# A change to a kernel

A Trainium2 kernel in raw Bass. Each change is traced through the code before it is run; then its result is given, and at the end why.

## The inputs

From the reference program:

~~~python
kernel_name = 'mk_xattn_ffn_d4_seqx_r8_a59b2f'
~~~

The reference program's inputs, by name, type and shape:

~~~text
x: float32 [32, 128, 128]
ctx_1024: float32 [32, 128, 128]
L0_xattn_Wg: float32 [128, 8]
L0_xattn_bg: float32 [8]
L0_xattn_W1: float32 [8, 128, 512]
L0_xattn_b1: float32 [8, 512]
L0_xattn_W2: float32 [8, 512, 128]
L0_xattn_b2: float32 [8, 128]
L0_ffn_centroids: float32 [8, 128]
L0_ffn_routing_bias: float32 [8]
L0_ffn_Wfc_r: float32 [8, 512, 128]
L0_ffn_Wproj_r: float32 [8, 128, 512]
L0_ffn_Wfc_sh: float32 [2, 512, 128]
L0_ffn_Wproj_sh: float32 [2, 128, 512]
L1_xattn_Wq: float32 [128, 128]
L1_xattn_bq: float32 [128]
L1_xattn_Wk: float32 [128, 128]
L1_xattn_bk: float32 [128]
L1_xattn_Wv: float32 [128, 128]
L1_xattn_bv: float32 [128]
L1_xattn_Wo: float32 [128, 128]
L1_xattn_bo: float32 [128]
L1_ffn_gate_w: float32 [8, 128]
L1_ffn_fc1_w: float32 [8, 512, 128]
L1_ffn_fc1_b: float32 [8, 1, 512]
L1_ffn_fc2_w: float32 [8, 512, 128]
L1_ffn_fc2_b: float32 [8, 1, 128]
L2_xattn_w_concat: float32 [128, 128]
L2_ffn_weight: float32 [128, 128]
L2_ffn_bias: float32 [128]
L3_xattn_Wq: float32 [16, 128, 8]
L3_xattn_Wk: float32 [16, 128, 8]
L3_xattn_Wv: float32 [16, 128, 8]
L3_xattn_Wo: float32 [128, 128]
L3_ffn_router_w: float32 [32, 128]
L3_ffn_router_bias: float32 [32]
L3_ffn_gate_w: float32 [32, 128, 128]
L3_ffn_up_w: float32 [32, 128, 128]
L3_ffn_down_w: float32 [32, 128, 128]
L3_ffn_sgate_w: float32 [512, 128]
L3_ffn_sup_w: float32 [512, 128]
L3_ffn_sdown_w: float32 [128, 512]
~~~

## The kernel

This version passes the check below. Parts that the changes do not touch are left out, as marked.

~~~python
from contextlib import ExitStack
import numpy as np
import concourse.bass as bass
from concourse import mybir
F32 = mybir.dt.float32
F32R = mybir.dt.float32r
BF16 = mybir.dt.bfloat16
F16 = mybir.dt.float16
FP8 = mybir.dt.float8e4
U32 = mybir.dt.uint32
I32 = mybir.dt.int32
ALU = mybir.AluOpType
ACT = mybir.ActivationFunctionType
AX = mybir.AxisListType
D = 128
TILES = 32
N = TILES * D
CH = 512
CHUNKS = N // CH
TPC = CH // D
PAIRS = CHUNKS // 2
EPS = 1e-5
EP = 40
MAXE = 36
HEADS = 16
HD = D // HEADS
PIECES = 3
GROUPS = HEADS // 4
OCT = 8
HR = D // OCT
# ... lines 31 to 36 left out
        self.sem, self.base, self.per, self.slots = sem, base, per, slots
        self.credit = per * slots
    def done(self, i):
        return i * self.per + (self.base + self.per * (1 + self.slots))
    def free(self, i):
        return i * self.per + (self.base + self.per)
class Chain:
    def __init__(self, sem):
        self.sem, self.count = sem, 0
    def __call__(self, eng, instruction):
        self.count += 1
        instruction.then_inc(self.sem, 1)
        eng.wait_ge(self.sem, self.count)
class Core:
    def __init__(self, nc, ctx):
        self.nc, self.ctx, self.counters, self.chains, self.idle = nc, ctx, {}, {}, {}
        self.passed = ctx.enter_context(nc.semaphore("s_passed"))
    def sb(self, name, shape, dt=F32, ctx=None):
        return (ctx or self.ctx).enter_context(self.nc.sbuf_tensor(name, shape, dt))
    def ps(self, name, ctx, shape=(128, CH), dt=F32):
        return ctx.enter_context(self.nc.psum_tensor(name, list(shape), dt))
    def counter(self, name, items, per=1, slots=2):
        if name not in self.counters:
            made = sum(n not in SOFTWARE for n in (*self.counters, *self.idle))
            if name not in self.idle and (name in SOFTWARE or made < SEMAPHORES):
                self.idle[name] = [self.ctx.enter_context(self.nc.semaphore(f"s_{name}")), 0]
            old = name if name in self.idle else next(n for n in self.idle if n not in SOFTWARE)
            self.counters[name] = self.idle.pop(old)
        sem, base = self.counters[name]
        self.counters[name][1] += (items + slots) * per
        return Counter(sem, base, per, slots)
# ... lines 68 to 70 left out
    def chain(self, name):
        if name not in self.chains:
            self.chains[name] = Chain(self.ctx.enter_context(self.nc.semaphore(f"s_{name}")))
        return self.chains[name]
def cols(i, n=CH):
    return bass.ds(i * n, n)
# ... lines 77 to 82 left out
def setup_phase(k, x, ctxT, router_w, router_b, logits, turned_bias):
    nc = k.nc
    with ExitStack() as here:
        stage = k.sb("ctx_stage", [128, CHUNKS, CH], F32, here)
        wr = k.sb("router_w", [D, 8], F32, here)
        br = k.sb("router_b", [128, 8], F32, here)
        bst = k.sb("first_bst", [128, TILES, 6], F32, here)
        agg = k.sb("first_agg", [128, TILES, 2], F32, here)
        std, rstd, shift = (k.sb(f"first_{w}", [128, TILES], F32, here) for w in ("std", "rstd", "shift"))
        ps = [k.ps(f"ps_logit{u}", here) for u in range(2)]
        loaded = k.counter("loaded", 2, 16, slots=0)
        arrived = [k.counter(f"arrived{c}", 1, 16, slots=0) for c in range(CHUNKS)]
        x_in = [k.counter(f"tokens_in{c}", 1, 16, slots=0) for c in range(CHUNKS)]
        high = k.counter("high", CHUNKS, slots=0)
        scored = k.counter("scored", CHUNKS, slots=0)
        kept = k.counter("kept", CHUNKS, slots=0)
        stats = k.counter("stats", CHUNKS, slots=0)
        merged = k.counter("merged", CHUNKS, slots=0)
        rooted = k.counter("rooted", CHUNKS, slots=0)
        inverted = k.counter("inverted", CHUNKS, slots=0)
        placed = k.counter("shifted", CHUNKS, slots=0)
        eps_ready = k.counter("eps_ready", 1, slots=0)
        made = k.chain("constants")
# ... lines 106 to 108 left out
        def _(sp):
            sp.dma_start(wr[:], router_w).then_inc(loaded.sem, 16)
            sp.dma_start(br[:], router_b.partition_broadcast(128)).then_inc(loaded.sem, 16)
# ... lines 112 to 118 left out
            zeros = k.xn[:].rearrange("p s n -> p (s n)").bitcast(F32)
# ... lines 120 to 127 left out
        def _(pool):
            pool.memset(k.eps[:], EPS).then_inc(eps_ready.sem, 1)
            pool.memset(k.xn[:].rearrange("p s n -> p (s n)")[:, :BLANK // 128 * DW].bitcast(F32), 0.0) \
                .then_inc(cleared.sem, 1)
            made(pool, pool.memset(k.rows[:, :, D:], 0.0))
            made(pool, pool.iota(k.slot[:], [[D, TPC]], base=0, channel_multiplier=1,
                                 allow_small_or_imprecise_dtypes=True))
            made(pool, pool.memset(k.ident[:], 0.0))
            made(pool, pool.affine_select(out=k.ident[:], in_=k.ident[:], compare_op=ALU.not_equal, fill=1.0,
                                          base=0, pattern=[[-1, D]], channel_multiplier=1))
        @block.scalar
        def _(act):
            nc.scalar.preload_act_table_set("sqrt_and_others")
            act.wait_ge(eps_ready.sem, eps_ready.done(0))
            for c in range(CHUNKS + 1):
                if c < CHUNKS:
                    part = cols(c, TPC)
                    act.wait_ge(merged.sem, merged.done(c))
                    act.activation(std[:, part], agg[:, part, 1], ACT.Sqrt, bias=k.eps[:]).then_inc(rooted.sem, 1)
                if c >= 1:
                    act.wait_ge(placed.sem, placed.done(c - 1))
                    for i in range((c - 1) * TPC, c * TPC):
                        act.activation(k.rows[:, i, :D], k.X[:, cols(i, D)], ACT.Identity, bias=shift[:, i:i + 1],
                                       scale=rstd[:, i:i + 1])
        @block.vector
        def _(dve):
            def place(c):
                part = cols(c, TPC)
                dve.wait_ge(rooted.sem, rooted.done(c))
                dve.reciprocal(rstd[:, part], std[:, part]).then_inc(inverted.sem, 1)
                dve.wait_ge(inverted.sem, inverted.done(c))
                dve.scalar_tensor_tensor(shift[:, part], agg[:, part, 0], -1.0, rstd[:, part], ALU.mult, ALU.mult) \
                    .then_inc(placed.sem, 1)
            dve.wait_ge(loaded.sem, loaded.done(1))
            for c in range(CHUNKS):
                dve.wait_ge(x_in[c].sem, x_in[c].done(0))
                for i in range(c * TPC, c * TPC + TPC):
                    done = dve.bn_stats(bst[:, i], k.X[:, cols(i, D)])
                done.then_inc(stats.sem, 1)
                dve.wait_ge(arrived[c].sem, arrived[c].done(0))
                hi, lo = (k.context[:, cols(c, TPC), part, :] for part in range(2))
                tok = stage[:, c].rearrange("p (t q) -> p t q", q=D)
                dve.tensor_copy(hi, tok).then_inc(high.sem, 1)
                dve.wait_ge(stats.sem, stats.done(c))
                for i in range(c * TPC, c * TPC + TPC):
                    done = dve.bn_aggr(agg[:, i], bst[:, i])
                done.then_inc(merged.sem, 1)
                dve.wait_ge(high.sem, high.done(c))
                dve.tensor_tensor(lo, tok, hi.bitcast(F32), ALU.subtract)
                dve.wait_ge(scored.sem, scored.done(c))
                dve.tensor_tensor(
                    logits[:, cols(c, TPC * 8)].rearrange("p (t e) -> p t e", e=8),
                    ps[c % 2][:, :TPC * 8].rearrange("p (t e) -> p t e", e=8),
                    br[:].unsqueeze(1).to_broadcast([128, TPC, 8]), ALU.add).then_inc(kept.sem, 1)
                if c >= 1:
                    place(c - 1)
            place(CHUNKS - 1)
        @block.tensor
        def _(pe):
            pe.wait_ge(loaded.sem, loaded.done(1))
            for c in range(CHUNKS):
                pe.wait_ge(arrived[c].sem, arrived[c].done(0))
                if c >= 2:
                    pe.wait_ge(kept.sem, kept.done(c - 2))
                for t in range(TPC):
                    last = pe.matmul(ps[c % 2][:, 8 * t:8 * t + 8], stage[:, c, D * t:D * t + D], wr[:],
                                     start=True, stop=True, skip_group_check=True)
# ... lines 195 to 468 stand in the diff
DW = D + PAY
BLANK = 9 * CH
BLANKS = 3
IN_ROWS = 4 * BLANK
LAST_E = 32
LAST_TILES = 96
LAST_BLANK = 8 * CH
LAST_BLANKS = 6
ROUND = 1.5 * 2.0 ** 30
CUT = 63
OUT_ROWS = TOP * N + 95 * 256
def send_rows(k, pool, rows, count, sem):
    for i in range(TILES):
        for j in range(count):
            pool.indirect_dma_start(k.in_rows[:], bass.IndirectOffsetOnAxis(ap=k.sent_to[:, j, i:i + 1], axis=0),
                                    rows[:, i], None).then_inc(sem, 16)
def route_phase(k, name, E, top, logits, rule, blocks, size=CH, bias=None, cap=None):
    nc = k.nc
    W = TILES * E
    L = TILES * (top if cap else 1)
    PARTS = N // size
    sort = E > 8
    tpb = size // D
    with ExitStack() as here:
        work = k.sb(f"{name}_work", [128, W], F32, here)
        val = k.sb(f"{name}_val", [128, W], F32, here)
        eq = k.sb(f"{name}_eq", [128, W], F32, here)
        picks = k.sb(f"{name}_picks", [128, top, W], F32, here)
        best8 = k.sb(f"{name}_best8", [128, TILES, 8], F32, here) if sort else None
        which8 = k.sb(f"{name}_which8", [128, TILES, 8], U32, here) if sort else None
        tops = k.sb(f"{name}_tops", [128, top, TILES], F32, here)
        rev = k.sb(f"{name}_rev", [128, E], F32, here)
        red = k.sb(f"{name}_red", [128, TILES], F32, here)
        before = k.sb(f"{name}_before", [128, 128], BF16, here)
# ... lines 503 to 523 left out
        ps_in = [k.ps(f"{name}_ps_in{b}", here) for b in range(banks)]
        ps_all = [k.ps(f"{name}_ps_all{b}", here) for b in range(banks)]
        ps_tab = k.ps(f"{name}_ps_tab", here)
        br = k.sb(f"{name}_br", [128, E], F32, here) if bias is not None else None
        loaded = k.counter("loaded", 1, 16) if bias is not None else None
        curves = 2 if rule == "sigmoid" else 1 if rule == "logits" else 1
        shifted = k.counter("shifted", curves)
        curved = k.counter("curved", curves)
        const = k.chain("constants")
        link = k.chain("dve_steps")
# ... lines 534 to 543 left out
        if bias is not None:
            @block.sync
            def _(sp):
                sp.nop().then_inc(loaded.sem, loaded.credit)
                sp.dma_start(br[:], bias.partition_broadcast(128)).then_inc(loaded.sem, 16)
                sp.wait_ge(loaded.sem, loaded.done(0))
        @block.gpsimd
        def _(pool):
            pool.nop().then_inc(ready.sem, ready.credit)
# ... lines 553 to 560 left out
            const(pool, pool.iota(k.rows[:, :, D:D + top], [[top * D, TILES], [1, top]], base=0,
# ... lines 562 to 570 left out
            pool.nop().then_inc(ready.sem, 1)
        @block.scalar
        def _(act):
            act.nop().then_inc(curved.sem, curved.credit)
            act.wait_ge(shifted.sem, shifted.done(0))
            if rule == "sigmoid":
                act.activation(val[:], logits[:], ACT.Sigmoid)
                act.activation(work[:], eq[:], ACT.Sigmoid).then_inc(curved.sem, 1)
                act.wait_ge(shifted.sem, shifted.done(1))
# ... lines 580 to 585 left out
        def _(pe):
            pe.nop().then_inc(counted.sem, counted.credit)
# ... lines 588 to 603 left out
        def _(dve):
            for s in (shifted, masks_ready):
                dve.nop().then_inc(s.sem, s.credit)
            if bias is not None:
                dve.wait_ge(loaded.sem, loaded.done(0))
            if rule == "sigmoid":
                dve.tensor_tensor(v3(eq[:]), v3(logits[:]),
                                              br[:].unsqueeze(1).to_broadcast([128, TILES, E]), ALU.add) \
                                                  .then_inc(shifted.sem, 1)
# ... lines 613 to 731 left out
def moe_phase(k, name, kind, E, top, blocks, w_dram, bias=None, shared=0, fixed=0):
# ... lines 733 to 746 left out
    with ExitStack() as here:
# ... lines 748 to 758 left out
        if shared:
# ... lines 760 to 766 left out
            high = k.counter("shared_high", shared, slots=0)
            low = k.counter("shared_low", shared, slots=0)
# ... lines 769 to 780 left out
        placed = k.counter("rows_placed", blocks, slots=0)
        link = k.chain("dve_steps")
        turned = k.counter("x_turned", blocks, slots=0)
        kept = k.counter("x_kept", blocks, slots=0)
# ... lines 785 to 792 left out
        def _(sp):
# ... lines 794 to 831 left out
        def _(pool):
# ... lines 833 to 844 left out
        def _(pe):
# ... lines 846 to 927 left out
        def _(act):
# ... lines 929 to 961 left out
        def _(dve):
# ... lines 963 to 997 left out
            def place(b):
                row = xr[:, b % ROWS_IN]
                mine = slice(b * TPB, b * TPB + TPB)
                dve.wait_ge(x_in[b % ROWS_IN].sem, x_in[b % ROWS_IN].done(b // ROWS_IN))
                if b > 0:
                    dve.wait_ge(placed.sem, placed.done(b - 1))
                link(dve, dve.scalar_tensor_tensor(home[:], row[:, :, D + 4], k.expert_at[:, b:b + 1], row[:, :, D],
                                                   ALU.not_equal, ALU.add))
                dve.copy_predicated(k.ids[:, mine], k.used[:, mine], home[:]).then_inc(placed.sem, 1)
# ... lines 1007 to 1025 left out
def gated_phase(k, name, E, top, w_dram, shared, choice, out):
# ... lines 1027 to 1029 left out
    HALF = TILES // 2
    NT = LAST_TILES
    NP = NT // 2
# ... lines 1033 to 1036 left out
    XIN, YOUT, GOT = 6, 4, 4 * TPC
    HROWS = HALF * top
    with ExitStack() as here:
# ... lines 1040 to 1056 left out
        got = [choice.rows[v // TPC][:, v % TPC] for v in range(GOT)]
        last_norm = choice.last
        psa = [k.ps(f"{name}_psa{u}", here, (128, 2 * CH)) for u in range(2)]
        psb = [k.ps(f"{name}_psb{u}", here, (128, 2 * CH)) for u in range(2)]
# ... lines 1061 to 1065 left out
        link = k.chain("dve_steps")
# ... lines 1067 to 1083 left out
        turned = k.counter("x_turned", 2 * NP, slots=0)
        kept = k.counter("x_kept", 2 * NP, slots=0)
# ... lines 1086 to 1090 left out
        last = k.counter("pair_second", 2 * NP, slots=0)
        ykept = k.counter("pair_rows", 2 * NP, slots=0)
        gathered = [k.counter(f"rows_back{v}", 2 * HALF * top // GOT, 32, slots=0) for v in range(GOT // 2)]
        weighed = k.counter("row_weighed", 2 * HALF * top, slots=0)
# ... lines 1095 to 1107 left out
        def _(sp):
# ... lines 1109 to 1134 left out
        def _(pool):
# ... lines 1136 to 1155 left out
        def _(pe):
# ... lines 1157 to 1193 left out
            def expert_places(n):
                _, found = nc.values_load_multi_w_load_instructions(
# ... lines 1196 to 1198 left out
            def one(p, stage):
# ... lines 1200 to 1224 left out
                else:
# ... lines 1226 to 1228 left out
                    for u, n in enumerate(tiles):
                        done = pe.matmul(psr[p % 2][:, cols(u, D)], ht[:, p % 2, cols(u, D)],
                                         wres[:, UP:][:, bass.ds(expert.pop(n), D)], start=True, stop=True,
                                         skip_group_check=True)
# ... lines 1233 to 1445 left out
    scale = float(np.float32(1.0) / np.float32(np.sqrt(np.float32(HD))))
# ... lines 1447 to 1453 left out
        ring = k.sb(f"{name}_ring", [128, 2, GROUPS, 4, 2 * D], F32R, here)
# ... lines 1455 to 1480 left out
        n_loads = (5 if stable else 1) + (3 if project else 0)
        loaded = k.counter("loaded", n_loads, 16)
# ... lines 1483 to 1499 left out
        shift = k.counter("shift", (GROUPS - stable) * TILES)
# ... lines 1501 to 1615 left out
            def split(i, u, q):
                c, n, m = chunk(i, u), i * 8 + (4 * u + q), i * 4 + (2 * u + q)
                out, ready, free = (mov, mov_ready, mov_out) if q == 0 else (flat, stat_ready, stat_out)
                pool.wait_ge(piece_out.sem, piece_out.done(n))
                pool.sem_inc(k.passed, 1)
                pool.wait_ge(free.sem, free.free(c))
                pool.sem_inc(k.passed, 1)
                pool.tensor_copy(out[:, 0], ptmp).then_inc(tmp_high.sem, 1)
                pool.wait_ge(tmp_high.sem, tmp_high.done(m))
                pool.tensor_tensor(out[:, 1], ptmp, out[:, 0].bitcast(F32), ALU.subtract).then_inc(ready.sem, 1)
# ... lines 1626 to 1790 left out
            def take(i, j):
                act.wait_ge(oturned.sem, oturned.done(batch(i, j)))
                act.wait_ge(oproj.sem, oproj.free(batch(i, j)))
                act.activation(ot[:, j % 2], psr[:, :D], ACT.Copy).then_inc(otaken.sem, 1)
# ... lines 1795 to 1888 left out
            def normalise(i, j):
                n = batch(i, j)
                dve.wait_ge(rawturned.sem, rawturned.done(n))
                o = psr[:, 2 * D:].rearrange("p (h v) -> p h v", v=HR)
                dve.wait_ge(onorm.sem, onorm.free(n))
                dve.reciprocal(rs[:, j % 2], o[:, :, HD]).then_inc(inverse.sem, 1)
                dve.wait_ge(inverse.sem, inverse.done(n))
                dve.wait_ge(oturned.sem, oturned.free(n))
                dve.tensor_tensor(ost[:, j % 2].rearrange("p (h d) -> p h d", d=HD), o[:, :, :HD],
                                            spread(rs[:, j % 2], HD), ALU.mult).then_inc(onorm.sem, 1)
# ... lines 1899 to 1929 left out
        self.shift = k.sb(f"{name}_shift", [128, 2, TPC], F32, ctx) if by_act else None
        self.placed = k.counter(f"{name}_shifted", CHUNKS, slots=0) if by_act else None
        self.bst, self.agg = small("bst", 6), small("agg", 2)
        self.root, self.log, self.var, self.fix, self.rstd = (small(w) for w in ("root", "log", "var", "fix", "rstd"))
        self.stats = k.counter(f"{name}_stats", tiles, slots=0)
        self.merged = k.counter(f"{name}_merged", tiles, slots=0)
        self.logged = k.counter(f"{name}_logged", CHUNKS, slots=0)
        self.rooted = k.counter(f"{name}_rooted", CHUNKS, slots=0)
        self.steps = 6 if by_act else 5
        self.refined = k.counter(f"{name}_refined", self.steps * CHUNKS, slots=0)
        self.normed = k.counter(f"{name}_normed", CHUNKS, slots=0)
        self.turned = k.counter(f"{name}_turned", CHUNKS, slots=0)
    def statistics(self, dve, c, first, count):
        for t in range(first, first + count):
            if c >= 2:
                dve.wait_ge(self.merged.sem, self.merged.done((c - 2) * TPC + t))
            dve.bn_stats(self.bst[:, c % 2, t], self.k.X[:, cols(c * TPC + t, D)]).then_inc(self.stats.sem, 1)
        dve.wait_ge(self.stats.sem, self.stats.done(c * TPC + first + count - 1))
        if c >= 2 and first == 0:
            dve.wait_ge(self.normed.sem, self.normed.done(c - 2))
        for t in range(first, first + count):
            dve.bn_aggr(self.agg[:, c % 2, t], self.bst[:, c % 2, t]).then_inc(self.merged.sem, 1)
# ... lines 1952 to 1984 left out
    def scale(self, act, c):
        u = c % 2
        act.wait_ge(self.placed.sem, self.placed.done(c))
        if c >= 1:
            act.wait_ge(self.turned.sem, self.turned.done(c - 1))
        for t in range(TPC):
            last = act.activation(self.xhat[:, t], self.k.X[:, cols(c * TPC + t, D)], ACT.Identity,
                                  bias=self.shift[:, u, t:t + 1], scale=self.rstd[:, u, t:t + 1])
        last.then_inc(self.normed.sem, 1)
# ... lines 1994 to 2001 left out
        self.bst, self.agg, self.root, self.log = earlier.bst, earlier.agg, earlier.root, earlier.log
        self.var, self.fix, self.rstd = earlier.var, earlier.fix, earlier.rstd
        self.shift = shift
        self.steps = 6
        self.placed = k.counter("nd_shifted", CHUNKS, slots=0)
        self.stats = k.counter("nd_stats", TILES, slots=0)
        self.merged = k.counter("nd_merged", TILES, slots=0)
        self.logged = k.counter("nd_logged", CHUNKS, slots=0)
        self.rooted = k.counter("nd_rooted", CHUNKS, slots=0)
        self.refined = k.counter("nd_refined", self.steps * CHUNKS, slots=0)
        self.normed = k.counter("nd_normed", CHUNKS, slots=0)
        self.turned = k.counter("nd_turned", CHUNKS, slots=0)
    def statistics(self, dve, c, first, count):
        if c == 0 and first == 0:
            dve.wait_ge(self.earlier.merged.sem, self.earlier.merged.done(TILES - 1))
            dve.wait_ge(self.earlier.normed.sem, self.earlier.normed.done(CHUNKS - 1))
        ChunkNorm.statistics(self, dve, c, first, count)
# ... lines 2019 to 2022 left out
    def scale(self, act, c):
        u = c % 2
        act.wait_ge(self.placed.sem, self.placed.done(c))
        if c >= 4:
            act.wait_ge(self.sent[c % 4].sem, self.sent[c % 4].done(TPC * TOP - 1))
            act.wait_ge(self.turned.sem, self.turned.done(c - 4))
        for t in range(TPC):
            last = act.activation(self.places[c % 4][:, t], self.k.X[:, cols(c * TPC + t, D)], ACT.Identity,
                                  bias=self.shift[:, u, t:t + 1], scale=self.rstd[:, u, t:t + 1])
        last.then_inc(self.normed.sem, 1)
# ... lines 2033 to 2044 left out
    def take(self, words):
        self.at += words
        return self.area[:, self.at - words:self.at]
# ... lines 2048 to 2050 left out
        E = LAST_E
        self.k, self.E = k, E
        kept = Kept(k.kept)
        k.got = kept.take(2 * TPC * 2 * D).rearrange("p (s t d) -> p s t d", s=2, t=TPC)
# ... lines 2055 to 2058 left out
        self.rows = [wide[:, :CH].rearrange("p (t d) -> p t d", d=D), wide[:, CH:].rearrange("p (t d) -> p t d", d=D),
                     k.xh4, flat.rearrange("p (t d) -> p t d", d=D)]
        self.small = kept.take(D)
        self.wr, self.br, self.rev = (kept.take(E) for _ in range(3))
# ... lines 2063 to 2071 left out
        self.shift = kept.take(2 * TPC).rearrange("p (u t) -> p u t", t=TPC)
# ... lines 2073 to 2075 left out
        self.scored = self.small
# ... lines 2077 to 2087 left out
        self.link = k.chain("dve_steps")
        self.sent = [k.counter(f"y_out{v}", 2 * TPC * TOP, 16, slots=0) for v in range(4)]
        self.last = LastNorm(k, self.shift, self.rows, self.sent, earlier)
        self.router_in = k.counter("router_in", 2, 16, slots=0)
        self.ready = k.counter("choice_ready", 1, slots=0)
        self.columns = k.counter("columns_kept", CHUNKS, slots=0)
        self.routed = k.counter("logits", CHUNKS, slots=0)
        self.logits_kept = k.counter("logits_kept", CHUNKS, slots=0)
        self.shifted = k.counter("shifted", CHUNKS, slots=0)
# ... lines 2097 to 2099 left out
        self.placed = k.counter("rows_placed", CHUNKS, slots=0)
# ... lines 2101 to 2107 left out
        made, E = self.k.chain("constants"), self.E
# ... lines 2109 to 2116 left out
        k, last = self.k, self.last
# ... lines 2118 to 2127 left out
        E = self.E
# ... lines 2129 to 2155 left out
        k, E, link, last, by_tile, every_tile = self.k, self.E, self.link, self.last, self.by_tile, self.every_tile
# ... lines 2157 to 2219 left out
        for first, shift, slots in ((0, 44, (3, 4)), (2, 46, (2, 3))):
# ... lines 2221 to 2242 left out
    scale = float(np.float32(1.0) / np.float32(np.sqrt(np.float32(HD))))
# ... lines 2244 to 2246 left out
    SLOTS = 3
# ... lines 2248 to 2254 left out
        ring = k.sb(f"{name}_ring", [128, SLOTS, GROUPS, 4, 2 * D], F32R, here)
        k.kept = k.sb("kept", [128, Choice.WORDS], F32, here)
# ... lines 2257 to 2267 left out
        got = k.got
        x8 = choice.small.bitcast(FP8)
        x16, o16 = k.xo16[:, 0], k.xo16[:, 1]
        wq = k.sb(f"{name}_wq", [D, D], F16, here)
        bq = k.sb(f"{name}_bq", [128, D], F32, here)
# ... lines 2273 to 2275 left out
        wf, step = k.scratch[:, :D], k.scratch[:, D:2 * D]
# ... lines 2277 to 2288 left out
        before = ChunkNorm(k, "na", None, xh4, kept=choice.norm_area)
        middle = ChunkNorm(k, "nb", here, xh5, by_act=True)
        after = ChunkNorm(k, "nc", here, xh6)
        loaded = k.counter("loaded", 7, 16, slots=0)
        brought = [k.counter(f"brought{u}", PAIRS, 16, slots=0) for u in range(2)]
# ... lines 2294 to 2303 left out
        wquant = k.counter("wquant", 1, slots=0)
# ... lines 2305 to 2314 left out
        rounded = k.counter("rounded", CHUNKS, slots=0)
# ... lines 2316 to 2340 left out
        link = k.chain("dve_steps")
        choice.begin_counting(before)
        last = choice.last
# ... lines 2344 to 2488 left out
            def add_returned(c, first):
                m = 2 * (c - 2) + first // 2
                if first == 0:
                    pool.wait_ge(brought[c % 2].sem, brought[c % 2].done(c // 2))
                for j in range(2):
                    for t in range(first, first + 2):
                        i = c * TPC + t
                        row = got[:, c % 2, t, cols(j, D)]
                        last = pool.tensor_scalar(row, row, k.gates[:, j, i:i + 1], None, ALU.mult)
                last.then_inc(weighed_rows.sem, 1)
                pool.wait_ge(weighed_rows.sem, weighed_rows.done(m))
                x = k.X[:, cols(2 * c + first // 2, 2 * D)].rearrange("p (t d) -> p t d", d=D)
                for j in range(2):
                    pool.tensor_tensor(x, x, got[:, c % 2, first:first + 2, cols(j, D)], ALU.add) \
                        .then_inc(added_rows.sem, 1)
                    if j == 0:
                        pool.wait_ge(added_rows.sem, added_rows.done(2 * m))
# ... lines 2506 to 2790 left out
            def take(n):
                act.wait_ge(oturned.sem, oturned.done(n))
                if n >= 2:
                    act.wait_ge(oproj.sem, oproj.done(n - 2))
                act.activation(ot[:, n % 2], psr[:, :D], ACT.Copy).then_inc(otaken.sem, 1)
# ... lines 2796 to 2874 left out
            def normalise(n):
                dve.wait_ge(rawturned.sem, rawturned.done(n))
                o = psr[:, 2 * D:].rearrange("p (h v) -> p h v", v=HR)
                if n >= 2:
                    dve.wait_ge(onorm.sem, onorm.done(n - 2))
                dve.reciprocal(rs[:, n % 2], o[:, :, HD]).then_inc(inverse.sem, 1)
                dve.wait_ge(inverse.sem, inverse.done(n))
                if n >= 2:
                    dve.wait_ge(oturned.sem, oturned.done(n - 2))
                dve.tensor_tensor(ost[:, n % 2].rearrange("p (h d) -> p h d", d=HD), o[:, :, :HD],
                                  spread(rs[:, n % 2], HD), ALU.mult).then_inc(onorm.sem, 1)
# ... lines 2886 to 2981 left out
        k.X = k.sb("X", [128, N])
        k.rows = k.sb("Y", [128, TILES, DW])
        k.Y = k.rows[:].rearrange("p t w -> p (t w)")[:, :N]
        with ExitStack() as same:
            k.columns = k.sb("columns", [128, 2, N], F32, same)
        k.xn = k.sb("xn", [128, 2, N], F32R)
        k.ident = k.sb("ident", [D, D])
        k.sent_to = k.sb("sent_to", [128, TOP, TILES], U32)
        k.gates = k.sb("gates", [128, TOP, TILES])
# ... lines 2991 to 2995 left out
        k.eps = k.sb("eps", [128, 1])
# ... lines 2997 to 3094 left out
    got = np.asarray(result.results[0]["out_x"])
    return np.ascontiguousarray(got.reshape(D, TILES, D).transpose(1, 0, 2))
~~~

## The check

Each version is built for the chip and then run in the instruction-level simulator with its race detector on. The run must end, and the outputs must be finite and agree with the reference within bounds. A version can fail by a data race, a semaphore race, a deadlock, NaN or inf, wrong values, a read of memory that it has not written, or a refusal by the build. The simulator fills memory that was never written with NaN and refuses most reads of bytes that still belong to an earlier tile. The race detector takes semaphore waits and drains, with what follows from them, as order. Queue order serves between TensorE's matmuls and transposes, except in the row-tile case below; on another engine it does not order a compute instruction's write after an earlier compute instruction's read, whatever the distance. It also counts as data races, when nothing orders them, two engines on one PSUM bank and 32-partition quadrant, reads included; two matmuls from different row tiles of one tiling mode into one bank and quadrant; and two Pool instructions in which different Q7 cores both read or both write the same 16 partitions, the cores being counted from each operand's start partition. A wait on an engine's compute instruction covers its earlier compute instructions. Most reads of SBUF or PSUM bytes last written under another tensor's name are refused, padding included.

## Change 1, to the kernel above

~~~diff
--- before.py
+++ after.py
@@ -195,274 +195,169 @@
                 last.then_inc(scored.sem, 1)
 def returned_rows(k, c, count):
     return k.out_rows[c * CH * count:(c + 1) * CH * count].rearrange("(t p j) d -> p t (j d)", p=D, j=count)
-def add_rows(k, dve, got, brought, weighed, c, count):
-    for m in range(TPC * count):
-        j, t = divmod(m, TPC)
-        n, i = c * TPC * count + m, c * TPC + t
-        if m == 0:
-            dve.wait_ge(brought.sem, brought.done(c // 2))
-        if j > 0:
-            dve.wait_ge(weighed.sem, weighed.done(n - TPC))
-        dve.scalar_tensor_tensor(k.X[:, cols(i, D)], got[:, t, cols(j, D)], k.gates[:, j, i:i + 1],
-                                 k.X[:, cols(i, D)], ALU.mult, ALU.add).then_inc(weighed.sem, 1)
-def norm_phase(k, name, add_y=False, routed=0, add_xn=False, router=None, quant=None, rows=False, columns=True):
+def norm_phase(k, name, routed=0, add_xn=False, router=None, rows=False, columns=True):
     nc = k.nc
-    turns = bool(columns or router or quant)
+    SLOTS = 4
     with ExitStack() as here:
-        ystage = k.sb(f"{name}_ystage", [128, 2, CH], F32, here) if add_y else None
-        got = k.sb(f"{name}_got", [128, 2, TPC, routed * D], F32, here) if routed else None
-        bst = k.sb(f"{name}_bst", [128, 2, TPC, 6], F32, here)
-        agg = k.sb(f"{name}_agg", [128, 2, TPC, 2], F32, here)
-        mv = k.sb(f"{name}_mv", [128, TILES * 2], F32, here)
-        var = k.sb(f"{name}_var", [128, TILES], F32, here)
-        std = k.sb(f"{name}_std", [128, TILES], F32, here)
-        rstd = k.sb(f"{name}_rstd", [128, TILES], F32, here)
+        got = k.sb(f"{name}_got", [128, SLOTS, TPC, routed * D], F32, here) if routed else None
+        bst = k.sb(f"{name}_bst", [128, TILES, 6], F32, here)
+        agg = k.sb(f"{name}_agg", [128, TILES, 2], F32, here)
+        std, rstd, shift = (k.sb(f"{name}_{w}", [128, TILES], F32, here) for w in ("std", "rstd", "shift"))
         ring = None if rows else k.sb(f"{name}_xn", [128, 4, TPC, D], F32, here)
-        xs = k.sb(f"{name}_xs", [128, 2, CH], F32, here)
-        psa = [k.ps(f"{name}_psa{u}", here) for u in range(2)]
+        xs = k.sb(f"{name}_xs", [128, 2, CH], F32, here) if router else None
         psb = [k.ps(f"{name}_psb{u}", here) for u in range(2)]
         psl = [k.ps(f"{name}_psl{u}", here) for u in range(2)]
-        staged = k.counter("staged", CHUNKS * add_y)
-        returned = k.counter("returned", CHUNKS * add_y)
-        added = k.counter("added", CHUNKS * add_y)
-        brought = [k.counter(f"brought{u}", PAIRS, 16) if routed else None for u in range(2)]
-        weighed = k.counter("row_weighed", TILES * routed)
-        stats = k.counter("stats", CHUNKS)
-        merged = k.counter("merged", CHUNKS)
-        kept_mv = k.counter("kept_mv", CHUNKS)
-        var_eps = k.counter("var_eps", 1)
-        rooted = k.counter("rooted", 1)
-        inverted = k.counter("inverted", 1)
-        normed = k.counter("normed", CHUNKS, slots=4)
-        turned = k.counter("turned", CHUNKS * turns, slots=4)
-        taken = k.counter("taken", CHUNKS * turns)
-        high = k.counter("high", CHUNKS * bool(columns or quant))
-        low = k.counter("low", CHUNKS * bool(columns or quant))
-        scored = k.counter("scored", CHUNKS * bool(router or quant))
-        kept = k.counter("kept", CHUNKS * bool(router or quant))
-        rounded = k.counter("rounded", CHUNKS * bool(quant))
-        xn_added = k.counter("xn_added", CHUNKS, slots=4) if add_xn else None
-        wquant = k.counter("wquant", int(bool(quant)))
-        link = k.chain("dve_steps")
+        brought = [k.counter(f"brought{u}", CHUNKS // SLOTS, 16, slots=0) if routed else None for u in range(SLOTS)]
+        weighed = k.counter("row_weighed", TILES * routed, slots=0)
+        stats = k.counter("stats", CHUNKS, slots=0)
+        merged = k.counter("merged", CHUNKS, slots=0)
+        rooted = k.counter("rooted", CHUNKS, slots=0)
+        inverted = k.counter("inverted", CHUNKS, slots=0)
+        placed = k.counter("shifted", CHUNKS, slots=0)
+        normed = k.counter("normed", CHUNKS, slots=0)
+        turned = k.counter("turned", CHUNKS, slots=0)
+        taken = k.counter("taken", CHUNKS, slots=0)
+        high = k.counter("high", CHUNKS, slots=0)
+        low = k.counter("low", CHUNKS, slots=0)
+        scored = k.counter("scored", CHUNKS, slots=0)
+        kept = k.counter("kept", CHUNKS, slots=0)
         n_loads = 0
         if router:
             wr_dram, br_dram, E, logits = router
             wr = k.sb(f"{name}_wr", [D, E], F32, here)
-            br = k.sb(f"{name}_br", [128, E], F32, here)
-            n_loads = 1 if br_dram is None else 2
-        if quant:
-            w_dram, b_dram = quant
-            n_loads = 2
-            wf = k.sb(f"{name}_wf", [D, D], F32, here)
-            step = k.sb(f"{name}_step", [D, D], F32, here)
-            wq = k.sb(f"{name}_wq", [D, D], F16, here)
-            bq = k.sb(f"{name}_bq", [D, 1], F32, here)
-            x8 = k.sb(f"{name}_x8", [128, 2, CH], FP8, here)
-            x16 = k.sb(f"{name}_x16", [128, 2, CH], F16, here)
-            o16 = k.sb(f"{name}_o16", [128, 2, CH], F16, here)
-        loaded = k.counter("loaded", n_loads, 16) if n_loads else None
+            n_loads = 1
+        loaded = k.counter("loaded", n_loads, 16, slots=0) if n_loads else None
         block = here.enter_context(nc.Block())
-        def normal(u, t, c):
+        def normal(c, t):
             if rows:
                 return k.rows[:, c * TPC + t, :D]
-            return ring[:, u, t]
+            return ring[:, c % 4, t]
         if n_loads or routed:
             @block.sync
             def _(sp):
-                if n_loads:
-                    sp.nop().then_inc(loaded.sem, loaded.credit)
                 if router:
                     sp.dma_start(wr[:], wr_dram).then_inc(loaded.sem, 16)
-                    if br_dram is not None:
-                        sp.dma_start(br[:], br_dram.partition_broadcast(128)).then_inc(loaded.sem, 16)
-                if quant:
-                    sp.dma_start(wf[:], w_dram).then_inc(loaded.sem, 16)
-                    sp.dma_start(bq[:], b_dram).then_inc(loaded.sem, 16)
                 if routed:
-                    for u in range(2):
-                        sp.nop().then_inc(brought[u].sem, brought[u].credit)
                     for c in range(CHUNKS):
-                        if c >= 2:
-                            sp.wait_ge(weighed.sem, weighed.done((c - 1) * TPC * routed - 1))
-                        sp.dma_start(got[:, c % 2], returned_rows(k, c, routed)).then_inc(brought[c % 2].sem, 16)
+                        if c >= SLOTS:
+                            sp.wait_ge(weighed.sem, weighed.done((c - SLOTS + 1) * TPC * routed - 1))
+                        sp.dma_start(got[:, c % SLOTS], returned_rows(k, c, routed)).then_inc(brought[c % SLOTS].sem, 16)
                 if n_loads:
                     sp.wait_ge(loaded.sem, loaded.done(n_loads - 1))
         @block.scalar
         def _(act):
-            for s in (staged, rooted, taken, rounded) + (() if quant else (high,)):
-                act.nop().then_inc(s.sem, s.credit)
             nc.scalar.preload_act_table_set("sqrt_and_others")
-            if add_y:
-                with act.Fori(0, PAIRS) as it:
-                    for u in range(2):
-                        c = it * 2 + u
-                        act.wait_ge(returned.sem, returned.free(c))
-                        act.sem_inc(k.passed, 1)
-                        act.activation(ystage[:, u], k.Y[:, cols(c)], ACT.Copy).then_inc(staged.sem, 1)
-            act.wait_ge(var_eps.sem, var_eps.done(0))
-            act.activation(std[:], var[:], ACT.Sqrt).then_inc(rooted.sem, 1)
-            if not turns:
-                return
-            with act.Fori(0, PAIRS) as it:
-                for u in range(2):
-                    c = it * 2 + u
-                    act.wait_ge(turned.sem, turned.done(c))
-                    if columns or quant:
-                        act.wait_ge(low.sem, low.free(c))
-                    if router:
-                        act.wait_ge(scored.sem, scored.free(c))
-                    act.activation(xs[:, u], psb[u][:], ACT.Copy).then_inc(taken.sem, 1)
-                    if columns and not quant:
-                        act.sem_inc(k.passed, 1)
-                        act.activation(k.xn[:, 0, cols(c)], psb[u][:], ACT.Copy).then_inc(high.sem, 1)
-                if quant:
-                    for u in range(2):
-                        c = it * 2 + u
-                        act.wait_ge(scored.sem, scored.done(c))
-                        act.wait_ge(kept.sem, kept.free(c))
-                        act.activation(o16[:, u], psl[u][:], ACT.Copy).then_inc(rounded.sem, 1)
+            def root(c):
+                part = cols(c, TPC)
+                act.wait_ge(merged.sem, merged.done(c))
+                act.activation(std[:, part], agg[:, part, 1], ACT.Sqrt, bias=k.eps[:]).then_inc(rooted.sem, 1)
+            def scale(c):
+                act.wait_ge(placed.sem, placed.done(c))
+                if c >= 4 and not rows:
+                    act.wait_ge(turned.sem, turned.done(c - 4))
+                for t in range(TPC):
+                    i = c * TPC + t
+                    done = act.activation(normal(c, t), k.X[:, cols(i, D)], ACT.Identity, bias=shift[:, i:i + 1],
+                                          scale=rstd[:, i:i + 1])
+                done.then_inc(normed.sem, 1)
+            def take(c):
+                act.wait_ge(turned.sem, turned.done(c))
+                if router:
+                    if c >= 2:
+                        act.wait_ge(scored.sem, scored.done(c - 2))
+                        if columns:
+                            act.wait_ge(low.sem, low.done(c - 2))
+                    act.activation(xs[:, c % 2], psb[c % 2][:], ACT.Copy).then_inc(taken.sem, 1)
+                if columns:
+                    act.activation(k.xn[:, 0, cols(c)], psb[c % 2][:], ACT.Copy).then_inc(high.sem, 1)
+            for c in range(CHUNKS + 1):
+                if c < CHUNKS:
+                    root(c)
+                if c >= 1:
+                    scale(c - 1)
+                    take(c - 1)
         @block.tensor
         def _(pe):
-            for s in (returned, turned, scored):
-                pe.nop().then_inc(s.sem, s.credit)
-            if turns:
-                if add_y:
-                    with pe.Fori(0, PAIRS) as it:
-                        for u in range(2):
-                            c = it * 2 + u
-                            pe.wait_ge(staged.sem, staged.done(c))
-                            pe.wait_ge(added.sem, added.free(c))
-                            for t in range(TPC):
-                                last = pe.transpose(psa[u][:, D * t:D * t + D], ystage[:, u, D * t:D * t + D], k.ident[:])
-                            last.then_inc(returned.sem, 1)
-                if n_loads:
-                    pe.wait_ge(loaded.sem, loaded.done(n_loads - 1))
-                if quant:
-                    pe.wait_ge(wquant.sem, wquant.done(0))
-                for i2 in range(PAIRS // 2):
-                    for w in range(2):
-                        for u in range(2):
-                            c = i2 * 4 + (2 * w + u)
-                            free = high if columns and not quant else taken
-                            pe.wait_ge(normed.sem, normed.done(c))
-                            pe.wait_ge(free.sem, free.free(c))
-                            for t in range(TPC):
-                                last = pe.transpose(psb[u][:, D * t:D * t + D], normal(2 * w + u, t, c), k.ident[:])
-                            last.then_inc(turned.sem, 1)
-                        for u in range(2):
-                            c = i2 * 4 + (2 * w + u)
-                            if router:
-                                pe.wait_ge(taken.sem, taken.done(c))
-                                pe.wait_ge(kept.sem, kept.free(c))
-                                for t in range(TPC):
-                                    last = pe.matmul(psl[u][:, E * t:E * t + E], xs[:, u, D * t:D * t + D], wr[:],
-                                                     start=True, stop=True, skip_group_check=True)
-                                last.then_inc(scored.sem, 1)
-                            if quant:
-                                pe.wait_ge(low.sem, low.done(c))
-                                pe.wait_ge(rounded.sem, rounded.free(c))
-                                pe.matmul(psl[u][:], wq[:], x16[:, u], start=True, stop=True).then_inc(scored.sem, 1)
+            if n_loads:
+                pe.wait_ge(loaded.sem, loaded.done(n_loads - 1))
+            for c in range(CHUNKS):
+                pe.wait_ge(normed.sem, normed.done(c))
+                if c >= 2 and router:
+                    pe.wait_ge(taken.sem, taken.done(c - 2))
+                if c >= 2 and columns:
+                    pe.wait_ge(high.sem, high.done(c - 2))
+                    if not router:
+                        pe.wait_ge(low.sem, low.done(c - 2))
+                for t in range(TPC):
+                    last = pe.transpose(psb[c % 2][:, D * t:D * t + D], normal(c, t), k.ident[:])
+                last.then_inc(turned.sem, 1)
+                if router:
+                    pe.wait_ge(taken.sem, taken.done(c))
+                    if c >= 2:
+                        pe.wait_ge(kept.sem, kept.done(c - 2))
+                    for t in range(TPC):
+                        last = pe.matmul(psl[c % 2][:, E * t:E * t + E], xs[:, c % 2, D * t:D * t + D], wr[:],
+                                         start=True, stop=True, skip_group_check=True)
+                    last.then_inc(scored.sem, 1)
         if add_xn:
             @block.gpsimd
             def _(pool):
-                pool.nop().then_inc(xn_added.sem, xn_added.credit)
                 for c in range(CHUNKS):
                     pool.wait_ge(normed.sem, normed.done(c))
                     here_x = k.X[:, cols(c)].rearrange("p (t d) -> p t d", d=D)
-                    pool.tensor_tensor(here_x, here_x, k.rows[:, c * TPC:c * TPC + TPC, :D], ALU.add) \
-                        .then_inc(xn_added.sem, 1)
-                pool.wait_ge(xn_added.sem, xn_added.done(CHUNKS - 1))
+                    pool.tensor_tensor(here_x, here_x, k.rows[:, c * TPC:c * TPC + TPC, :D], ALU.add)
         @block.vector
         def _(dve):
-            for s in (added, weighed, stats, merged, kept_mv, var_eps, inverted, normed, low, kept, wquant) + \
-                    ((high,) if quant else ()):
-                dve.nop().then_inc(s.sem, s.credit)
-            if n_loads:
-                dve.wait_ge(loaded.sem, loaded.done(n_loads - 1))
-            if quant:
-                link(dve, dve.tensor_scalar(wf[:], wf[:], 448.0, -448.0, ALU.min, ALU.max))
-                link(dve, dve.tensor_scalar(step[:].bitcast(U32), wf[:].bitcast(U32), 0x7F800000, None,
-                                            ALU.bitwise_and))
-                link(dve, dve.tensor_scalar(step[:], step[:], 2.0 ** -6, 1.5 * 2.0 ** 20, ALU.max, ALU.mult))
-                link(dve, dve.tensor_tensor(wf[:], wf[:], step[:], ALU.add))
-                dve.tensor_tensor(wq[:], wf[:], step[:], ALU.subtract).then_inc(wquant.sem, 1)
-            for it in range(PAIRS):
-                chunks = [(u, it * 2 + u) for u in range(2)]
-                if add_y:
-                    for u, c in chunks:
-                        dve.wait_ge(returned.sem, returned.done(c))
-                        dve.tensor_tensor(k.X[:, cols(c)], k.X[:, cols(c)], psa[u][:], ALU.add).then_inc(added.sem, 1)
-                for u, c in chunks:
-                    add_rows(k, dve, got[:, u] if routed else None, brought[u], weighed, c, routed)
-                for u, c in chunks:
-                    if add_y:
-                        dve.wait_ge(added.sem, added.done(c))
-                    if routed:
-                        dve.wait_ge(weighed.sem, weighed.done((c + 1) * TPC * routed - 1))
-                    dve.wait_ge(merged.sem, merged.free(c))
-                    for t in range(TPC):
-                        last = dve.bn_stats(bst[:, u, t], k.X[:, bass.ds(c * CH + D * t, D)])
-                    last.then_inc(stats.sem, 1)
-                for u, c in chunks:
-                    dve.wait_ge(stats.sem, stats.done(c))
-                    dve.wait_ge(kept_mv.sem, kept_mv.free(c))
-                    for t in range(TPC):
-                        last = dve.bn_aggr(agg[:, u, t], bst[:, u, t])
-                    last.then_inc(merged.sem, 1)
-                for u, c in chunks:
-                    dve.wait_ge(merged.sem, merged.done(c))
-                    dve.tensor_copy(mv[:, cols(c, TPC * 2)], agg[:, u].rearrange("p t s -> p (t s)")) \
-                        .then_inc(kept_mv.sem, 1)
-            dve.wait_ge(kept_mv.sem, kept_mv.done(CHUNKS - 1))
-            dve.tensor_scalar(var[:], mv[:].rearrange("p (t s) -> p t s", s=2)[:, :, 1], EPS, None,
-                                          ALU.add).then_inc(var_eps.sem, 1)
-            dve.wait_ge(rooted.sem, rooted.done(0))
-            dve.reciprocal(rstd[:], std[:]).then_inc(inverted.sem, 1)
-            dve.wait_ge(inverted.sem, inverted.done(0))
-            def normalise(w):
-                for u in range(2):
-                    c = 2 * w + u
-                    if turns and not rows:
-                        dve.wait_ge(turned.sem, turned.free(c))
-                    for t in range(TPC):
-                        last = dve.tensor_scalar(normal(2 * (w % 2) + u, t, c), k.X[:, bass.ds(c * CH + D * t, D)],
-                                                 mv[:, bass.ds(c * (TPC * 2) + 2 * t, 1)],
-                                                 rstd[:, bass.ds(c * TPC + t, 1)], ALU.subtract, ALU.mult)
-                    last.then_inc(normed.sem, 1)
-            def split(w):
-                chunks = [(u, 2 * w + u) for u in range(2)]
-                for u, c in chunks:
-                    if columns or quant:
+            def add_returned(c):
+                for m in range(TPC * routed):
+                    j, t = divmod(m, TPC)
+                    n, i = c * TPC * routed + m, c * TPC + t
+                    if m == 0:
+                        dve.wait_ge(brought[c % SLOTS].sem, brought[c % SLOTS].done(c // SLOTS))
+                    if j > 0:
+                        dve.wait_ge(weighed.sem, weighed.done(n - TPC))
+                    dve.scalar_tensor_tensor(k.X[:, cols(i, D)], got[:, c % SLOTS, t, cols(j, D)],
+                                             k.gates[:, j, i:i + 1], k.X[:, cols(i, D)], ALU.mult, ALU.add) \
+                        .then_inc(weighed.sem, 1)
+            def statistics(c):
+                if routed:
+                    dve.wait_ge(weighed.sem, weighed.done((c + 1) * TPC * routed - 1))
+                for i in range(c * TPC, c * TPC + TPC):
+                    done = dve.bn_stats(bst[:, i], k.X[:, cols(i, D)])
+                done.then_inc(stats.sem, 1)
+            def merge(c):
+                dve.wait_ge(stats.sem, stats.done(c))
+                for i in range(c * TPC, c * TPC + TPC):
+                    done = dve.bn_aggr(agg[:, i], bst[:, i])
+                done.then_inc(merged.sem, 1)
+            def place(c):
+                part = cols(c, TPC)
+                dve.wait_ge(rooted.sem, rooted.done(c))
+                dve.reciprocal(rstd[:, part], std[:, part]).then_inc(inverted.sem, 1)
+                dve.wait_ge(inverted.sem, inverted.done(c))
+                dve.scalar_tensor_tensor(shift[:, part], agg[:, part, 0], -1.0, rstd[:, part], ALU.mult, ALU.mult) \
+                    .then_inc(placed.sem, 1)
+            def split(c):
+                if columns:
+                    dve.wait_ge(high.sem, high.done(c))
+                    source = psb[c % 2][:]
+                    if router:
                         dve.wait_ge(taken.sem, taken.done(c))
-                    if quant:
-                        dve.tensor_copy(x8[:, u], xs[:, u], saturate=False).then_inc(high.sem, 1)
-                        dve.wait_ge(high.sem, high.done(c))
-                        dve.wait_ge(scored.sem, scored.free(c))
-                        dve.tensor_copy(x16[:, u], x8[:, u]).then_inc(low.sem, 1)
-                    elif columns:
-                        dve.wait_ge(high.sem, high.done(c))
-                        dve.tensor_tensor(k.xn[:, 1, cols(c)], xs[:, u], k.xn[:, 0, cols(c)].bitcast(F32),
-                                                  ALU.subtract).then_inc(low.sem, 1)
-                if quant:
-                    for u, c in chunks:
-                        dve.wait_ge(rounded.sem, rounded.done(c))
-                        dve.tensor_scalar(k.Y[:, cols(c)], o16[:, u], bq[:], None, ALU.add).then_inc(kept.sem, 1)
+                        source = xs[:, c % 2]
+                    dve.tensor_tensor(k.xn[:, 1, cols(c)], source, k.xn[:, 0, cols(c)].bitcast(F32), ALU.subtract) \
+                        .then_inc(low.sem, 1)
                 if router:
-                    for u, c in chunks:
-                        dve.wait_ge(scored.sem, scored.done(c))
-                        out = logits[:, cols(c, TPC * E)]
-                        if br_dram is None:
-                            dve.tensor_copy(out, psl[u][:, :TPC * E]).then_inc(kept.sem, 1)
-                        else:
-                            dve.tensor_tensor(out.rearrange("p (t e) -> p t e", e=E),
-                                                       psl[u][:, :TPC * E].rearrange("p (t e) -> p t e", e=E),
-                                                       br[:].unsqueeze(1).to_broadcast([128, TPC, E]), ALU.add) \
-                                                           .then_inc(kept.sem, 1)
-            normalise(0)
-            for w in range(PAIRS):
-                if w + 1 < PAIRS:
-                    normalise(w + 1)
-                split(w)
+                    dve.wait_ge(scored.sem, scored.done(c))
+                    dve.tensor_copy(logits[:, cols(c, TPC * E)], psl[c % 2][:, :TPC * E]).then_inc(kept.sem, 1)
+            for c in range(CHUNKS + 2):
+                if c < CHUNKS:
+                    add_returned(c)
+                    statistics(c)
+                    merge(c)
+                if 1 <= c <= CHUNKS:
+                    place(c - 1)
+                if c >= 2:
+                    split(c - 2)
 NBLOCKS = 96
 TOP = 4
 PAY = 8
~~~

### Trace

1. The hunk, in order.
 - `add_rows` is deleted and `norm_phase` loses `add_y` and `quant`.
 - `got` goes from 2 to 4 slots. `bst`, `agg`, `std`, `rstd` and `shift` now cover all 32 tiles; `mv`, `var` and `ystage` go.
 - `xs` exists only with `router`, and the two `psa` banks go.
 - All counters become `slots=0`. The item counts of `taken`, `high`, `low`, `scored` and `kept` become plain `CHUNKS`.
 - SP loads into `got[:, c % 4]`. ACT does root, scale and take. PE transposes into `psb[c % 2]` and scores into `psl[c % 2]`. Pool adds the rows. DVE does sums, statistics, place and split.

2. Returned rows. `brought[u]` has `CHUNKS // SLOTS` = 2 items of 16.
 - Chunks 0 to 3 load at once, with thresholds base+16.
 - Chunk 4 waits `weighed.done(1*TPC*routed - 1)`, the last DVE use of chunk 0, and DVE then waits `brought[0].done(1)`, base+32.
 - Chunk 7 waits the end of chunk 3.
 - The second load into a slot is issued only after DVE consumed the first, so no two loads share a semaphore in flight. This closes on the `c >= SLOTS` wait.

3. DVE sums and statistics, with routed=2, chunk 0. m=0..3 write X tiles 0..3. m=4 waits `weighed.done(0)` before reading tile 0 again. `statistics` waits `weighed.done(7)`, `merge` waits `stats.done(0)`, and `merged` goes up. The Trainium skill warns that the DRAIN does not make a same-engine read-after-write safe; each such pair here has a wait. `bst` and `agg` no longer rotate, so no reuse wait is due.

4. The root path. ACT waits `merged.done(c)` and reads `agg` with `bias=k.eps[:]`. `k.eps` is an F32 [128,1] tensor, written in setup by `pool.memset(k.eps[:], EPS)` under that name, and is a legal pointer bias. DVE waits `rooted`, takes the reciprocal, waits `inverted`, and forms shift = -mean*rstd. ACT waits `placed`, which covers the earlier reciprocal. Identity of rstd*x + shift is the right normal form. Closed.

5. Could PE, ACT and DVE lock in a ring within one call?
 - DVE iteration 0 gives merged(0). Iteration 1 gives merged(1), then place(0), which needs rooted(0) from ACT trip 0.
 - ACT trip 1 roots 1, scales 0 and takes 0 after turned(0).
 - DVE trip 2 merges 2, places 1 and splits 0.
 - PE chunk 2 waits high(0), low(0) or kept(0), all available by DVE trip 2.
 - Middle, ACT trip 5: `take(4)` waits scored(2) and low(2), from PE chunk 2 and DVE trip 4.
 - Last: ACT trip 8 scales and takes 7; DVE trip 8 places 7 and splits 6; trip 9 splits 7.
 No ring appears with local counts starting at the semaphores' true values.

6. PSUM banks. With columns and no router, ACT reads `psb[c % 2]` and increments `high`. DVE waits `high.done(c)` before reading the same bank. PE chunk c+2 waits high(c) and low(c). With a router, DVE reads `xs` instead, and PE waits taken(c) and, with columns, high(c). `xs[c % 2]` is rewritten only after scored(c-2) and, with columns, low(c-2). `psl` is read after `scored` and rewritten after `kept`. No two engines share a bank at once.

7. Pool `add_xn`. It waits `normed.done(c)`, so ACT's reads of X chunk c and writes of `k.rows` are complete, and DVE's statistics precede through placed. Chunks are disjoint in X. The last instruction has no increment of its own; its order against later phases rests on the end of `nc.Block()`, which is not shown, as with ACT's last rows in `setup_phase`. No race is visible inside the phase.

8. Ring and rows. `normal(c, t)` uses `ring[:, c % 4]`; ACT waits turned(c-4) from c=4. With rows, each chunk has its own place. Closed by that wait. In space, `got` grows by 2*TPC*routed*D*4 bytes, 8 KiB at routed=2, while `ystage` is conditional and two PSUM banks are released; the whole total cannot be formed from the printed lines.

9. Do the increments on each counter equal its declared items? This matters because `counter` does `self.counters[name][1] += (items + slots) * per` and later `done(i)` is `i * per + (base + per*(1+slots))`. A semaphore is kept across phases with its base, through `self.idle.pop(old)`. A declared item that is never incremented leaves the base above the real value for every later user.
 - `turned`, `normed`, `stats`, `merged`, `rooted`, `inverted`, `shifted`: 8 items, 8 increments. Equal.
 - `weighed`: TILES*routed, equal. `brought`: 2*16 each, equal.
 - `taken`: 8 items; the only increment lies under `if router:` in `take`. Without a router it gets 0.
 - `scored`, `kept`: 8 items each; incremented only under `if router:`. Without a router, 0.
 - `high`, `low`: 8 items each; incremented only under `if columns:`. With `columns=False`, 0.
 The old code counted `CHUNKS * bool(router or quant)` for `scored` and `kept`, and `CHUNKS * bool(columns or quant)` for `high` and `low`, and its `taken` rose on every turning call. The new declarations drop that.

10. Is a call without one of the two present? The callers are left out. The new text itself caters for both: `if not router: pe.wait_ge(low.sem, low.done(c - 2))` serves columns without a router, and `if columns:` inside the router branch of `take` serves a router with or without columns. The default `router=None` points the same way.

11. Followed by hand, for a call with columns and no router, then a call with a router. Let `taken` hold value v and base v. The first call moves the base to v+8 and leaves the value at v. In the second, ACT's take(0) raises it to v+1. PE then waits `taken.done(0)` = v+9. ACT's take(1) needs turned(1), which PE issues only after that wait. The value stops at v+1 and PE waits for ever. In the same way `kept.done(0)` and `scored.done(0)` lie 8 too high. A router call with `columns=False` leaves `high` and `low` 8 too high for a later user. A recycled semaphore under another name, by `next(n for n in self.idle ...)`, carries the same shortfall, so a different phase can hang on it as well. Lines 68 to 70 are left out; the base kept in `self.idle` shows no reset.

12. Weighing. Data order, banks and local progress hold. The cross-phase semaphore bases fail on any schedule once a call omits router or columns and its semaphore is used again. It would pass only if every call had both, or the short semaphores were never reused. The forecast is a wait above the reachable count, a hang, with doubt left by the unseen calls.

Verdict before the run: it deadlocks (chance of passing: 30 in 100).

### Result

The version deadlocked.

~~~text
DeadlockException: Deadlock detected!
simulate(): machine quiescent with 58 timeline(s) still parked — deadlock:
  core 0 I-12100: parked on SemWait { wait: SyncWait { sync_type: semaphore, id: 168, ant_name: Some("s_turned"), wait_mode: sem_ge_imm, wait_value: Some(18), wait_reg: None }, receive_overhead_ns: 8 }
  core 0 I-12168: parked on SemWait { wait: SyncWait { sync_type: semaphore, id: 169, ant_name: Some("s_taken"), wait_mode: sem_ge_imm, wait_value: Some(17), wait_reg: None }, receive_overhead_ns: 29 }
[cut]
~~~

## Trying a fix

Steps 9 and 11 found it. `s_taken` 17 fits `taken.done(0)` over base 16, and `s_turned` 18 fits `turned.done(1)` likewise, step 11's pair of waits. `taken`, `scored` and `kept` need items only with `router`; `high` and `low` only with `columns`.

~~~diff
--- before.py
+++ after.py
@@ -217,9 +217,9 @@
         normed = k.counter("normed", CHUNKS, slots=0)
         turned = k.counter("turned", CHUNKS, slots=0)
-        taken = k.counter("taken", CHUNKS, slots=0)
-        high = k.counter("high", CHUNKS, slots=0)
-        low = k.counter("low", CHUNKS, slots=0)
-        scored = k.counter("scored", CHUNKS, slots=0)
-        kept = k.counter("kept", CHUNKS, slots=0)
+        taken = k.counter("taken", CHUNKS * bool(router), slots=0)
+        high = k.counter("high", CHUNKS * bool(columns), slots=0)
+        low = k.counter("low", CHUNKS * bool(columns), slots=0)
+        scored = k.counter("scored", CHUNKS * bool(router), slots=0)
+        kept = k.counter("kept", CHUNKS * bool(router), slots=0)
         n_loads = 0
         if router:
~~~

Each count now carries the same condition as its increments, so every call advances the base by exactly what the semaphore gains. A count of 0 with `slots=0` leaves the base alone, and no wait uses such a counter. No memory or bank changes. The remaining risk is a second fault hidden by the deadlock, in a later phase or in callers not printed; the waits inside the phase recount cleanly, so a pass is likely. Chance of passing: 88 in 100.

The patched version passed the check.

The run confirms that conditional counts remove the deadlock and that no further fault shows under the simulator; the patched version was not run on a chip. It cures the fault: only declared counts change, no wait or order is added, and nothing of the change is given up. The pass does not test the five counts one by one, and the printed lines of the deadlock message name only waits that fit `taken` and `turned`. The printed code shows no other place to mend.

## Why change 1 failed

A kept semaphore's base moves by the declared items, `self.counters[name][1] += (items + slots) * per`, whether or not anything increments it, so each count must carry the condition of its increments. The rule comes from the code. Before, `scored` and `kept` carried `bool(router or quant)`, `high` and `low` `bool(columns or quant)`, and `taken` rose on every turning call. A chip would hang too: the Trainium skill's page on debugging hangs lists unsatisfiable semaphore waits as a cause; not run there.

The trace in hindsight. Steps 9 and 11 decided it, and both hold. Step 10 rested on left-out callers. The patch changes a count only in a call that lacks `router` or `columns`, so the deadlock and the pass together show that such a call runs, and the parked wait on `s_taken` points to one without a router; which call it is stays unprinted. Step 7 rested on the unseen block end. The shortfalls in `kept`, `scored`, `high` and `low` that step 9 also named are gone in the patched version; no run shows them hanging by themselves.

To carry over. When a rewrite changes a counter's declared items or its increments, and its semaphore's base carries over to a later user, recount both under every combination of flags that the phase can be called with, here with and without `router` and `columns`.
